# A change to a kernel

A Trainium2 kernel in raw Bass. Each change is traced through the code before it is run; then its result is given, and at the end why.

## The inputs

From the reference program:

~~~python
kernel_name = 'mk_seq_preln_d4_jaxref_r8_28ea6c'
~~~

The reference program's inputs, by name, type and shape:

~~~text
L0_attn_x: float32 [8, 256, 128]
L0_attn_Wq: float32 [128, 128]
L0_attn_Wv: float32 [128, 128]
L0_attn_Wo: float32 [128, 128]
L0_attn_Wg: float32 [128, 128]
L0_attn_beta: float32 [16]
L0_attn_ln_gamma: float32 [128]
L0_attn_ln_beta: float32 [128]
L0_ffn_Wg: float32 [128, 8]
L0_ffn_W1: float32 [8, 128, 512]
L0_ffn_b1: float32 [8, 512]
L0_ffn_W2: float32 [8, 512, 128]
L0_ffn_b2: float32 [8, 128]
L1_attn_wqk: float32 [128, 128]
L1_attn_bqk: float32 [128]
L1_attn_gamma: float32 [2, 128]
L1_attn_beta: float32 [2, 128]
L1_attn_wv: float32 [128, 128]
L1_attn_bv: float32 [128]
L1_attn_rel_bias: float32 [32]
L1_ffn_Wr: float32 [128, 8]
L1_ffn_br: float32 [8]
L1_ffn_W1: float32 [8, 128, 512]
L1_ffn_W2: float32 [8, 512, 128]
L2_attn_omega_raw: float32 [128]
L2_attn_B_weight: float32 [128, 128]
L2_ffn_w12: float32 [8, 256, 128]
L2_ffn_w3: float32 [8, 128, 128]
L2_ffn_shared_w1: float32 [512, 128]
L2_ffn_shared_w2: float32 [512, 128]
L2_ffn_shared_w3: float32 [128, 512]
L2_ffn_router_w: float32 [8, 128]
L2_ffn_expert_bias: float32 [8]
L3_attn_qkv_w: float32 [384, 128]
L3_attn_qkv_b: float32 [384]
L3_attn_proj_w: float32 [128, 128]
L3_attn_proj_b: float32 [128]
L3_ffn_W1: float32 [8, 128, 512]
L3_ffn_b1: float32 [8, 512]
L3_ffn_W2: float32 [8, 512, 128]
L3_ffn_b2: float32 [8, 128]
L3_ffn_Wr: float32 [128, 8]
L3_ffn_br: float32 [8]
~~~

## The kernel

This version passes the check below. Parts that the changes do not touch are left out, as marked.

~~~python
from contextlib import ExitStack
import math
import numpy as np
import concourse.bass as bass
from concourse import mybir
F32 = mybir.dt.float32
BF16 = mybir.dt.bfloat16
I32 = mybir.dt.int32
ALU = mybir.AluOpType
ACT = mybir.ActivationFunctionType
AX = mybir.AxisListType
P = 128
D = 128
NB, L = 8, 256
T = NB * L
NTILE = T // P
CH = 512
NCH = T // CH
TPC = CH // P
E = 8
FF = 512
# ... lines 22 to 24 left out
HEADS, HD = 16, 8
# ... lines 26 to 32 left out
MU, STD = math.sqrt(0.5), math.sqrt(0.25 * math.pi)
TINY = 1e-30
STAGES = 8
def rope_tables():
    inv = 1.0 / 10000.0 ** (np.arange(0, HD, 2, dtype=np.float32) / HD)
    ang = np.arange(L, dtype=np.float32)[None, :] * np.concatenate([inv, inv]).astype(np.float32)[:, None]
    cos, sin = (np.tile(f(ang).astype(np.float32), (HEADS, 1)) for f in (np.cos, np.sin))
    scale = np.float32(HD ** -0.5)
    return np.ascontiguousarray(np.stack([-cos * scale, -sin * scale, cos, sin], axis=1))
# ... lines 42 to 57 left out
def build(nc, a, out):
    ctx = ExitStack()
    def sb(name, shape, dt=F32):
        return ctx.enter_context(nc.sbuf_tensor(name, shape, dt))
    sems = {}
    def S(name):
        if name not in sems:
            sems[name] = ctx.enter_context(nc.semaphore(name))
        return sems[name]
    with ctx:
        x_sb = sb("x_sb", [P, NTILE, D])
        xn = sb("xn", [P, NTILE, D])
# ... lines 70 to 73 left out
        ident = sb("ident", [P, P])
        ones = sb("ones", [P, P])
        before = sb("before", [P, P])
# ... lines 77 to 79 left out
        psum = ctx.enter_context(nc.psum_tensor("psum", [P, 8, CH], F32))
# ... lines 81 to 84 left out
        state = sb("state", [P, CH])
        lam_col = sb("lam_col", [P, 4])
        lam = sb("lam", [P, L])
# ... lines 88 to 90 left out
        cols1 = sb("cols1", [P, 5])
        bv1 = sb("bv1", [P, D])
        table = sb("table", [NBUCKET, 1])
        table_all = sb("table_all", [NBUCKET, P])
        bucket = sb("bucket", [NBUCKET, BIASW])
        bias_row = sb("bias_row", [P, BIASW])
        rel = sb("rel", [P, L])
        causal = sb("causal", [P, P])
        att = sb("att", [P, 3, 2, 3 * P])
        att_z, att_g, att_r = (att[:, z] for z in range(3))
        w_b2 = sb("w_b2", [P, D])
        om = sb("om", [P, 8])
        wave = sb("wave", [P, 2, 8])
        w1_a = sb("w1_a", [P, E, FF])
        w2_a = sb("w2_a", [P, E, KF, D])
        w1_b = sb("w1_b", [P, E, FF])
        w2_b = sb("w2_b", [P, E, KF, D])
        b1_all = sb("b1_all", [P, E, FF])
        b2_all = sb("b2_all", [P, E, D])
        b1_cols = sb("b1_cols", [P, KF, E])
        idle = att[:].rearrange("p z u t -> p (z u t)")[:, 0:2 * KF * P].rearrange("p (k d) -> p k d", d=P)
        wave_a = w1_b[:].rearrange("p e f -> p (e f)")[:, 0:NB * 3 * P].rearrange("p (b t) -> p b t", b=NB)
        wave_b = w2_b[:].rearrange("p e k d -> p (e k d)")[:, 0:NB * 3 * P].rearrange("p (b t) -> p b t", b=NB)
        q_slab = w1_b[:].rearrange("p e f -> p (e f)").bitcast(BF16).rearrange("p (u h t) -> p u h t", u=2, h=HEADS)
        k_slab = w2_b[:].rearrange("p e k d -> p (e k d)").bitcast(BF16).rearrange("p (u h t) -> p u h t", u=2, h=HEADS)
        q_parts = [buf[:].bitcast(BF16)[:, T * z:T * (z + 1)] for buf, z in ((buf_a, 0), (buf_a, 1), (buf_b, 0))]
        k_parts = [buf[:].bitcast(BF16)[:, T * z:T * (z + 1)] for buf, z in ((buf_b, 1), (buf_c, 0), (buf_c, 1))]
        w5 = sb("w5", [P, E * 3 * P + 3 * FF])
        w12 = w5[:, 0:E * 2 * P].rearrange("p (e h) -> p e h", e=E)
# ... lines 120 to 127 stand in the diff
        own6 = own6[:, 4 * L:4 * L + 8 * D]
        w_qkv, w_rot = own6[:, 0:3 * D], own6[:, 3 * D:5 * D]
        bv6, pb6, w_p6 = (own6[:, z * D:(z + 1) * D] for z in (5, 6, 7))
# ... lines 131 to 138 stand in the diff
        thr = sb("thr", [P, NTILE])
        tile_no = sb("tile_no", [1, 40])
        rt = sb("rt", [P, 24, E * NTILE])
        rs = sb("rs", [P, 24, NTILE])
        slot = sb("slot", [P, 2, NTILE], I32)
        eid_f = sb("eid_f", [1, 40, E])
        eid_s = sb("eid_s", [1, 40])
        eid = sb("eid", [1, 40], I32)
        xs = sb("xs", [P, 4, D])
        xst = sb("xst", [P, 2, P])
# ... lines 149 to 154 stand in the diff
        sorted_x = nc.dram_tensor("sorted_x", [40 * P, D], F32, kind="Internal").ap()
        sorted_y = nc.dram_tensor("sorted_y", [40 * P, D], F32, kind="Internal").ap()
        def bank(n, lo=0, hi=CH):
            return psum[:, n, lo:hi]
        def tile_cols(i):
            return slice(i * P, (i + 1) * P)
        def chunk_cols(c):
            return slice(c * CH, (c + 1) * CH)
        def em(r):
            return rt[:, r, :].rearrange("p (e i) -> p e i", e=E)
        def by_tile(r):
            return rt[:, r, :].rearrange("p (e i) -> p i e", e=E)
        def over_e(ap):
            return ap.rearrange("p (o i) -> p o i", o=1).to_broadcast([P, E, NTILE])
        def over_i(ap):
            return ap.rearrange("p (e o) -> p e o", o=1).to_broadcast([P, E, NTILE])
        def x_rows(i):
            return x_sb[:, i, :]
        def x_chunk(c):
            return x_sb[:, TPC * c:TPC * (c + 1), :].rearrange("p i d -> p (i d)")
        x_flat = a["L0_attn_x"].rearrange("b l d -> (b l) d").rearrange("(i p) d -> p i d", p=P)
        out_flat = out.rearrange("b l d -> (b l) d").rearrange("(i p) d -> p i d", p=P)
        block = ctx.enter_context(nc.Block())
        class Chain:
            def __init__(self, eng, name):
                self.eng, self.sem, self.n = eng, S(name), 0
            def __call__(self, ins):
                ins.then_inc(self.sem, 1)
                self.n += 1
# ... lines 184 to 190 left out
        moe_cfg = {
            1: dict(k=2, w1=w1_a, w2=w2_a, bias=True, act=ACT.Relu, r=0),
            3: dict(k=1, w1=w1_b, w2=w2_b, bias=False, act=ACT.Gelu, r=1),
            7: dict(k=1, w1=w1_a, w2=w2_a, bias=True, act=ACT.Relu, r=3),
# ... lines 195 to 198 left out
        def sp_moe(sp, n):
            nt, t0 = moe_tiles(moe_cfg[n]["k"]), moe_cfg[n]["t0"]
            def load(j, u):
                sp.dma_start(xs[:, u, :], sorted_x[bass.ds(j * P, P), :]).then_inc(S(f"xs_in{u}"), 16)
            def store(j, u):
                sp.wait_ge(S("moe_y_sb"), j + (t0 + 1))
                sp.dma_start(sorted_y[bass.ds(j * P, P), :], ys[:, u, :]).then_inc(S(f"y_out{u}"), 16)
# ... lines 206 to 214 left out
        def sp_block6(sp):
            def leave(c):
                for name, parts, dram in (("q6", q_parts, q_dram), ("k6", k_parts, k_dram)):
                    sp.wait_ge(S(name), c + 1)
                    for part in range(3):
                        sp.dma_start(dram[part, :, chunk_cols(c)], parts[part][:, chunk_cols(c)]).then_inc(S("qk_out"), 16)
            def load(s, u):
                for slab, dram, terms in ((q_slab, q_dram, Q_TERMS), (k_slab, k_dram, K_TERMS)):
                    for t, part in enumerate(terms):
                        sp.dma_start(slab[HD * t:HD * (t + 1), u, :, :],
                                     dram[part][:, bass.ds(s * L, L)].rearrange("(h d) t -> d h t", d=HD))\
                            .then_inc(S(f"slab_in{u}"), 16)
            leave(0)
# ... lines 228 to 231 left out
            for c in range(1, NCH):
                leave(c)
            sp.wait_ge(S("qk_out"), 16 * 6 * NCH)
            with sp.Fori(1, NB // 2) as g:
                for u in range(2):
                    sp.wait_ge(S("s6"), g * (2 * HEADS) - (1 - u) * HEADS)
                    load(g * 2 + u, u)
        @block.sync
        def _(sp):
# ... lines 241 to 251 left out
            for n, name in ((1, "L1_ffn_br"), (2, "L2_ffn_expert_bias"), (3, "L3_ffn_br")):
                sp.dma_start(rbias[n][:], a[name].rearrange("(o e) -> o e", o=1).to_broadcast([P, E]))\
# ... lines 254 to 256 left out
            sp.dma_start(b1_all[:], a["L0_ffn_b1"].rearrange("(o e) f -> o e f", o=1).to_broadcast([P, E, FF]))\
                .then_inc(S("w_moe1_in"), 16)
            sp.dma_start(b2_all[:], a["L0_ffn_b2"].rearrange("(o e) f -> o e f", o=1).to_broadcast([P, E, D]))\
# ... lines 260 to 265 left out
            sp.dma_start(bv1[:], a["L1_attn_bv"].rearrange("(o d) -> o d", o=1).to_broadcast([P, D])).then_inc(S("w2_in"), 16)
# ... lines 267 to 272 left out
            for dst, name in ((w12[:], "L2_ffn_w12T"), (w3[:], "L2_ffn_w3T"), (w_s1[:], "L2_ffn_shared_w1T"),
                              (w_s2[:], "L2_ffn_shared_w2T"),
                              (w_s3[:], a["L2_ffn_shared_w3T"].rearrange("(k p) d -> p k d", p=P))):
                sp.dma_start(dst, a[name] if isinstance(name, str) else name).then_inc(S("w5_in"), 16)
# ... lines 277 to 281 left out
            if STAGES > 2:
# ... lines 283 to 286 left out
                sp.dma_start(rel[:], skew[:, 0:L]).then_inc(S("rel_in"), 16)
            if STAGES > 1:
                sp_moe(sp, 1)
                for dst, src in ((w1_a[:], a["L3_ffn_W1"].rearrange("e p f -> p e f")),
                                 (w2_a[:], a["L3_ffn_W2"].rearrange("e (k p) d -> p e k d", p=P)),
                                 (b1_all[:], a["L3_ffn_b1"].rearrange("(o e) f -> o e f", o=1).to_broadcast([P, E, FF])),
                                 (b2_all[:], a["L3_ffn_b2"].rearrange("(o e) d -> o e d", o=1).to_broadcast([P, E, D])),
# ... lines 294 to 297 left out
            if STAGES > 6:
                sp.wait_ge(S("offsets"), 1)
                for dst, src in ((w_qkv, a["L3_attn_qkv_wT"]), (b_qk[:], a["L3_attn_qkv_bT"]), (pair_turn[:], a["const_pair"]),
                                 (rope, a["const_rope"]),
                                 (bv6, a["L3_attn_qkv_b"][2 * D:3 * D].rearrange("(o d) -> o d", o=1).to_broadcast([P, D])),
                                 (pb6, a["L3_attn_proj_b"].rearrange("(o d) -> o d", o=1).to_broadcast([P, D])),
# ... lines 304 to 313 left out
        def pool_moe(gp, n):
            cfg = moe_cfg[n]
            for k in range(cfg["k"]):
                gp.wait_ge(S(f"slots{n}"), k + 1)
                for i in range(NTILE):
                    gp.indirect_dma_start(
                        out=sorted_x[:, :], out_offset=bass.IndirectOffsetOnAxis(ap=slot[:, k, i:i + 1], axis=0),
                        in_=xn[:, i, :], in_offset=None).then_inc(S(f"scattered{n}"), 16)
# ... lines 322 to 324 left out
            for i in range(NTILE):
                for k in range(cfg["k"]):
                    dst = (buf_a, buf_b)[k]
                    gp.indirect_dma_start(
                        out=dst[:, tile_cols(i)], out_offset=None, in_=sorted_y[:, :],
                        in_offset=bass.IndirectOffsetOnAxis(ap=slot[:, k, i:i + 1], axis=0))\
                        .then_inc(S(f"back{i // TPC}"), 16)
        def pool_block6(gp):
            gp.wait_ge(S("x_done4"), NCH)
            gp.memset(q_slab.rearrange("p u h t -> p (u h t)"), 0.0).then_inc(S("slab_zero"), 1)
            gp.memset(k_slab.rearrange("p u h t -> p (u h t)"), 0.0).then_inc(S("slab_zero"), 1)
        @block.gpsimd
        def _(gp):
            gp.memset(ident[:], 0.0).then_inc(S("consts"), 1)
# ... lines 339 to 341 left out
            gp.affine_select(out=ident[:], in_=ident[:], compare_op=ALU.not_equal, fill=1.0, base=0,
# ... lines 343 to 353 left out
            gp.dma_start(lam_col[:, 0:1], a["L0_attn_beta"].rearrange("(h o) -> h o", o=1).to_broadcast([RH, D // RH]))\
# ... lines 355 to 367 left out
        def act_xt(act, n, c):
            act.wait_ge(S("xt_ps"), NCH * n + c + 1)
            act.activation(xt[:, chunk_cols(c)], bank(c % 2), ACT.Copy).then_inc(S("xt"), 1)
        def act_block0(act):
# ... lines 372 to 375 left out
            def ret_rows(c):
                act.wait_ge(S("ret_ps"), c + 1)
                act.activation(buf_c[:, chunk_cols(c)], bank(5), ACT.Copy).then_inc(S("ret_rows"), 1)
# ... lines 379 to 388 left out
            for c in range(NCH):
                act.wait_ge(S("rn_ps"), c + 1)
                act.activation(buf_b[:, chunk_cols(c)], bank(c % 2), ACT.Identity, scale=gb[:, 0:1], bias=gb[:, 1:2])\
                    .then_inc(S("rn"), 1)
        def act_moe(act, n):
# ... lines 394 to 398 left out
            if n == 1:
                act.wait_ge(S("gap1"), 1)
                act.activation(rs[:, 11, :], rs[:, 10, :], ACT.Exp).then_inc(S("gap_exp1"), 1)
# ... lines 402 to 404 left out
            def rows(j, u):
                act.wait_ge(S("moe_xst_ps"), j + (t0 + 1))
                if not (isinstance(j, int) and j < 2):
                    act.wait_ge(S("moe_h_ps"), j + (t0 - 1))
                act.activation(xst[:, u, :], bank(u, 0, P), ACT.Copy).then_inc(S("moe_xst"), 1)
            def hidden(j, u):
                act.wait_ge(S("moe_ht_ps"), j + (t0 + 1))
                if not (isinstance(j, int) and j < 2):
                    act.wait_ge(S("moe_y_ps"), j + (t0 - 1))
                act.activation(hidt[:, u, :], bank(4 + u), cfg["act"]).then_inc(S("moe_ht"), 1)
# ... lines 415 to 426 left out
        def act_block2(act):
            act_norm(act, 2)
            def qk(c):
# ... lines 430 to 432 left out
                act.activation(hid[:, c % 2, :], bank(2 + c % 2), ACT.Silu, bias=cols1[:, 0:1]).then_inc(S("qk2"), 1)
            def values(c):
                act.wait_ge(S("v_lin2"), c + 1)
                act.activation(buf_c[:, chunk_cols(c)], hidt[:, c % 2, :], ACT.Silu).then_inc(S("v2"), 1)
# ... lines 437 to 444 left out
            for b in range(NB):
# ... lines 446 to 449 left out
        def act_block4(act):
            act.activation(om[:, 1:2], om[:, 0:1], ACT.Abs).then_inc(S("abs4"), 1)
            act.wait_ge(S("abs4"), 1)
            act.activation(om[:, 2:3], om[:, 1:2], ACT.Exp, scale=-1.0).then_inc(S("exp4"), 1)
            act.wait_ge(S("exp4"), 1)
            act.activation(om[:, 3:4], om[:, 2:3], ACT.Ln, bias=1.0).then_inc(S("ln4"), 1)
            act_norm(act, 4)
            act_xt(act, 4, 0)
            for c in range(NCH):
# ... lines 459 to 463 left out
                act.activation(wave_a[:, 2 * c:2 * c + 2, P:], bank(2 + c % 2).rearrange("p (b t) -> p b t", t=L),
                               ACT.Copy, scale=float(np.float32(DT) ** 2)).then_inc(S("force4"), 1)
        def act_proj6(act):
            for c in range(NCH):
                act.wait_ge(S("ot_ps6"), c + 1)
                act.activation(buf_a[:, chunk_cols(c)], bank(c % 2), ACT.Copy).then_inc(S("ot6"), 1)
        def act_block5(act):
            act_norm(act, 5)
            for c in range(NCH):
                act_xt(act, 5, c)
            act.wait_ge(S("logit_ps"), 3)
            act.activation(em(0), bank(2, 0, NTILE * E).rearrange("p (i e) -> p e i", e=E), ACT.Sigmoid)\
                .then_inc(S("scores5"), 1)
            def chunk(c):
                for m in range(UNITS):
                    n, u = UNITS * c + m, m % 2
                    if not (isinstance(c, int) and n < 2):
                        act.wait_ge(S("h5"), n - 1)
                    act.wait_ge(S("up5"), n + 1)
                    act.activation(hid[:, u, :], bank(u), ACT.Silu).then_inc(S("silu5"), 1)
            chunk(0)
            with act.Fori(1, NCH) as c:
                chunk(c)
        def act_block6(act):
            act_norm(act, 6)
            act_xt(act, 6, 0)
            for c in range(NCH):
                if c + 1 < NCH:
                    act_xt(act, 6, c + 1)
                for src, part, ready, done in ((hid, 0, "f6", "p0_6"), (hidt, 1, "r6", "p1_6")):
                    for z, parts in enumerate((q_parts, k_parts)):
                        act.wait_ge(S(ready), 2 * c + z + 1)
                        act.activation(parts[part][:, chunk_cols(c)], src[:, z, :], ACT.Copy).then_inc(S(done), 1)
            def steps(g, first=False):
# ... lines 498 to 521 stand in the diff
            act.activation(lam_col[:, 1:2], lam_col[:, 0:1], ACT.Exp, scale=-math.log(2.0)).then_inc(S("lam_exp"), 1)
            act_block0(act)
            if STAGES > 1:
                act_moe(act, 1)
            if STAGES > 2:
                act_block2(act)
            if STAGES > 3:
                act_moe(act, 3)
            if STAGES > 4:
                act_block4(act)
            if STAGES > 5:
                act_block5(act)
            if STAGES > 6:
                act_block6(act)
                act_proj6(act)
            if STAGES > 7:
                act_moe(act, 7)
        def pe_xt(pe, n, c):
            pe.wait_ge(S("xn"), NTILE * n + TPC * (c + 1))
            if c >= 2:
                pe.wait_ge(S("xt"), NCH * n + c - 1)
            for j in range(TPC):
                last = pe.transpose(bank(c % 2, j * P, (j + 1) * P), xn[:, TPC * c + j, :], ident[:])
            last.then_inc(S("xt_ps"), 1)
        def pe_block0(pe):
            pe.wait_ge(S("w0_in"), 16 * 6)
            def project(c):
                pe.wait_ge(S("xt"), NCH * 0 + c + 1)
                for w, b, used, done in ((w_v, 3, "state", "v_ps"), (w_q, 2, "ret", "q_ps"), (w_g, 4, "gate", "g_ps")):
                    if c >= 1:
                        pe.wait_ge(S(used), 2 * c if used == "state" else c)
                    pe.matmul(bank(b), w[:], xt[:, chunk_cols(c)], start=True, stop=True).then_inc(S(done), 1)
            def turn(c):
# ... lines 555 to 557 left out
                for j in range(TPC):
                    last = pe.transpose(bank(5, j * P, (j + 1) * P), buf_b[:, tile_cols(TPC * c + j)], ident[:])
# ... lines 560 to 568 left out
            def turn_back(c):
# ... lines 570 to 572 left out
                for j in range(TPC):
                    last = pe.transpose(bank(c % 2, j * P, (j + 1) * P), xn[:, TPC * c + j, :], ident[:])
# ... lines 575 to 597 left out
        def pe_moe(pe, n):
# ... lines 599 to 607 left out
            def turn_rows(g, u4, u):
                pe.wait_ge(S(f"xs_in{u4}"), g * 16 + (t0 * 4 + 16))
                pe.transpose(bank(u, 0, P), xs[:, u4, :], ident[:]).then_inc(S("moe_xst_ps"), 1)
            def up(j, u):
                e = pe.value_load(eid[0:1, bass.ds(j, 1)], min_val=0, max_val=E - 1)
                pe.wait_ge(S("moe_xst"), j + (t0 + 1))
                pe.matmul(bank(2 + u), xst[:, u, :], w1[:, bass.ds(e, 1), :], start=True, stop=True)\
                    .then_inc(S("moe_h_ps"), 1)
            def turn_hidden(j, u):
                pe.wait_ge(S("moe_h"), j + (t0 + 1))
                if not (isinstance(j, int) and j < 2):
                    pe.wait_ge(S("moe_ht"), j + (t0 - 1))
                for k in range(KF):
                    last = pe.transpose(bank(4 + u, k * P, (k + 1) * P), hid[:, u, k * P:(k + 1) * P], ident[:])
                last.then_inc(S("moe_ht_ps"), 1)
            def down(j, u):
                e = pe.value_load(eid[0:1, bass.ds(j, 1)], min_val=0, max_val=E - 1)
                if not (isinstance(j, int) and j < 2):
                    pe.wait_ge(S("moe_y_sb"), j + (t0 - 1))
                pe.wait_ge(S("moe_ht"), j + (t0 + 1))
                for k in range(KF):
                    last = pe.matmul(bank(6 + u, 0, D), hidt[:, u, k * P:(k + 1) * P], w2[:, bass.ds(e, 1), k, :],
# ... lines 630 to 650 left out
        def pe_block2(pe):
# ... lines 652 to 665 left out
            def scores(b):
# ... lines 667 to 669 left out
                t0 = b * L
                pe.matmul(bank(6 + b % 2, 0, L), buf_b[:, t0:t0 + P], buf_a[:, t0:t0 + L], start=True, stop=True)
                pe.matmul(bank(6 + b % 2, L, L + P), buf_b[:, t0 + P:t0 + L], buf_a[:, t0 + P:t0 + L],
                          start=True, stop=True).then_inc(S("s_ps2"), 1)
            scores(0)
            for b in range(NB):
                if b + 1 < NB:
# ... lines 677 to 687 left out
        def pe_block4(pe):
# ... lines 689 to 696 left out
            for c in range(NCH):
                pe.wait_ge(S("solved4"), c // 2 + 1)
                for j in range(TPC):
                    b, h = 2 * c + j // 2, j % 2
                    last = pe.transpose(bank(4 + c, j * P, (j + 1) * P), wave_b[:, b, (1 + h) * P:(2 + h) * P], ident[:])
                last.then_inc(S("v_ps4"), 1)
        def pe_block5(pe):
# ... lines 704 to 706 left out
            def up(c, m):
                n, u = UNITS * c + m, m % 2
                if not (isinstance(c, int) and n < 2):
# ... lines 710 to 712 left out
                rhs = xt[:, bass.ds(c * CH, CH)]
                pe.matmul(bank(u), wa, rhs, start=True, stop=True)
                pe.matmul(bank(4 + u), wb, rhs, start=True, stop=True).then_inc(S("up5"), 1)
            def down(c, m):
                n, u, e = UNITS * c + m, m % 2, m - KF
                first = isinstance(c, int) and c == 0
                if m == 0 and not first:
# ... lines 720 to 723 left out
                for j in range(TPC):
                    if m < KF:
                        last = pe.matmul(bank(3, j * P, (j + 1) * P), hidt[:, u, tile_cols(j)], w_s3[:, m, :],
                                         start=(m == 0 and j == 0), stop=(m == KF - 1), skip_group_check=True)
                    else:
                        last = pe.matmul(bank(6 + e % 2, j * P, (j + 1) * P), hidt[:, u, tile_cols(j)], w3[:, e, :],
# ... lines 730 to 742 left out
            for e in range(E):
                pe.wait_ge(S("idle"), e + 1)
                for k in range(KF):
                    last = pe.matmul(bank(6 + e // 4, (e % 4) * P, (e % 4 + 1) * P), idle[:, (e % 2) * KF + k, :],
                                     w2_a[:, e, k, :], start=(k == 0), stop=(k == KF - 1))
                last.then_inc(S("idle_ps"), 1)
        def pe_block6(pe):
            pe.wait_ge(S("w_rot"), 2)
            pe.wait_ge(S("w6_in"), 16 * 7)
            pe.matmul(bank(7, 0, 2), pair_turn[:], b_qk[:, 0:2], start=True, stop=True).then_inc(S("b_rot_ps"), 1)
            pe_xt(pe, 6, 0)
            for c in range(NCH):
                if c + 1 < NCH:
                    pe_xt(pe, 6, c + 1)
                pe.wait_ge(S("xt"), NCH * 6 + c + 1)
                for b, w, free in ((2, w_qkv[:, 0:D], 0), (3, w_rot[:, 0:D], 0),
                                   (4, w_qkv[:, D:2 * D], 1), (5, w_rot[:, D:2 * D], 1)):
                    if c >= 1:
                        pe.wait_ge(S("f6"), 2 * c - 1 + free)
                    pe.matmul(bank(b), w, xt[:, chunk_cols(c)], start=True, stop=True).then_inc(S("qk_ps6"), 1)
                if c >= 1:
                    pe.wait_ge(S("v6"), c)
                for j in range(TPC):
                    last = pe.matmul(bank(6, j * P, (j + 1) * P), xt[:, tile_cols(TPC * c + j)], w_qkv[:, 2 * D:3 * D],
                                     start=True, stop=True)
                last.then_inc(S("v_ps6"), 1)
            pe.wait_ge(S("v6"), NCH)
            def score(g, i, skip=False):
                g, i = (g + 1, i - 2 * HEADS) if i >= 2 * HEADS else (g, i)
# ... lines 772 to 781 stand in the diff
                g, i = (g + 1, i - 2 * HEADS) if i >= 2 * HEADS else (g, i)
                n = g * (2 * HEADS) + i
                pe.wait_ge(S("exp6"), n + 1)
                if not (isinstance(n, int) and n < 2):
# ... lines 786 to 839 stand in the diff
                    last = pe.transpose(bank(c % 2, j * P, (j + 1) * P), xn[:, TPC * c + j, :], ident[:])
                last.then_inc(S("ot_ps6"), 1)
                pe.wait_ge(S("ot6"), c + 1)
                if c >= 2:
                    pe.wait_ge(S("x_done6"), c - 1)
                for j in range(TPC):
                    last = pe.matmul(bank(2 + c % 2, j * P, (j + 1) * P), buf_a[:, tile_cols(TPC * c + j)], w_p6,
                                     start=True, stop=True)
                last.then_inc(S("proj_ps6"), 1)
        @block.tensor
        def _(pe):
            pe.wait_ge(S("consts"), 8)
            if STAGES > 2:
                pe_rel_bias(pe)
            pe_block0(pe)
            if STAGES > 1:
                pe_moe(pe, 1)
            if STAGES > 2:
                pe_block2(pe)
            if STAGES > 3:
                pe_moe(pe, 3)
            if STAGES > 4:
                pe_block4(pe)
            if STAGES > 6:
                pe_offsets(pe)
            if STAGES > 5:
                pe_block5(pe)
            if STAGES > 6:
                pe_block6(pe)
# ... lines 869 to 874 left out
        def dve_var(v, ch, n, st, tag="x"):
# ... lines 876 to 886 left out
            ch.link(v.reciprocal(lnt[:, 5, :], lnt[:, 7, :]))
        def dve_norm(v, ch, n, src, done):
            for i in range(NTILE):
                v.tensor_scalar(xn[:, i, :], src(i), lnt[:, 0, i:i + 1], lnt[:, 5, i:i + 1], ALU.subtract, ALU.mult)\
                    .then_inc(S(done), 1)
        def dve_block0(v, ch):
# ... lines 893 to 897 left out
            for r in range(L // P):
# ... lines 899 to 903 left out
            dve_norm(v, ch, 0, x_rows, "xn")
            for c in range(NCH):
# ... lines 906 to 908 left out
                for s in range(CH // L):
                    v.tensor_tensor_scan(state[:, s * L:(s + 1) * L], lam[:],
                                         bank(3, s * L, (s + 1) * L), 0.0, ALU.mult, ALU.add).then_inc(S("state"), 1)
# ... lines 912 to 934 left out
        def dve_choose(v, ch, logits, best, top, one_hot):
            ch.link(v.tensor_reduce(rs[:, best, :], by_tile(logits), AX.X, ALU.max))
            ch.link(v.tensor_tensor(em(6), em(logits), over_e(rs[:, best, :]), ALU.is_equal))
            ch.link(v.tensor_tensor(em(6), em(6), over_i(desc[:]), ALU.mult))
            ch.link(v.tensor_reduce(rs[:, top, :], by_tile(6), AX.X, ALU.max))
            ch.link(v.tensor_tensor(em(one_hot), over_i(desc[:]), over_e(rs[:, top, :]), ALU.is_equal))
        def dve_slots(v, ch, n, k):
# ... lines 942 to 945 left out
            ch.link(v.tensor_reduce(rs[:, 4, 0:E], counts.rearrange("p (e i) -> p e i", e=E), AX.X, ALU.add))
# ... lines 947 to 949 left out
            ch.link(v.tensor_reduce(rs[:, 6, 0:E], em(9), AX.X, ALU.add))
            ch.link(v.tensor_tensor_scan(rs[:, 7, 0:E], ones[:, 0:E], rs[:, 6, 0:E], 0.0, ALU.mult, ALU.add))
            ch(v.tensor_tensor(rs[:, 8, 0:E], rs[:, 7, 0:E], rs[:, 6, 0:E], ALU.subtract))
            ends = rs[0:1, 7, 0:E].rearrange("p (o e) -> p o e", o=1).to_broadcast([1, nt, E])
            nos = tile_no[:, 0:nt].rearrange("p (j o) -> p j o", o=1).to_broadcast([1, nt, E])
            ch.link(v.tensor_tensor(eid_f[:, 0:nt, :], ends, nos, ALU.is_le))
            ch.link(v.tensor_reduce(eid_s[:, 0:nt], eid_f[:, 0:nt, :], AX.X, ALU.add))
# ... lines 957 to 962 left out
            for c in range(k):
                ch.link(v.tensor_tensor(rt[:, 8, :], rt[:, 9, :], rt[:, 1 + c, :] if k > 1 else rt[:, 3, :], ALU.mult))
                ch.link(v.tensor_reduce(rs[:, 13, :], by_tile(8), AX.X, ALU.add))
# ... lines 966 to 968 left out
        def dve_moe(v, ch, n):
# ... lines 970 to 972 left out
            dve_norm(v, ch, n, x_rows, "xn")
# ... lines 974 to 994 left out
            if n == 1:
                v.wait_ge(S("gap_exp1"), 1)
                ch.link(v.tensor_scalar(rs[:, 12, :], rs[:, 11, :], 1.0, None, ALU.add))
                ch.link(v.reciprocal(rs[:, 14, :], rs[:, 12, :]))
                ch.link(v.tensor_tensor(rs[:, 15, :], rs[:, 11, :], rs[:, 14, :], ALU.mult))
            def hidden(j, u):
                if cfg["bias"]:
                    e = v.value_load(eid[0:1, bass.ds(j, 1)], min_val=0, max_val=E - 1)
                if not (isinstance(j, int) and j < 2):
                    v.wait_ge(S("moe_ht_ps"), j + (t0 - 1))
                v.wait_ge(S("moe_h_ps"), j + (t0 + 1))
                if cfg["bias"]:
                    ins = v.tensor_tensor(hid[:, u, :], bank(2 + u), b1_all[:, bass.ds(e, 1), :], ALU.add)
                else:
                    ins = v.tensor_copy(hid[:, u, :], bank(2 + u))
                ins.then_inc(S("moe_h"), 1)
            def result(g, j, u4):
                if cfg["bias"]:
                    e = v.value_load(eid[0:1, bass.ds(j, 1)], min_val=0, max_val=E - 1)
                if not isinstance(g, int) or g > 0:
                    v.wait_ge(S(f"y_out{u4}"), g * 16 + t0 * 4)
                v.wait_ge(S("moe_y_ps"), j + (t0 + 1))
                if cfg["bias"]:
                    ins = v.tensor_tensor(ys[:, u4, :], bank(6 + u4 % 2, 0, D), b2_all[:, bass.ds(e, 1), :], ALU.add)
# ... lines 1019 to 1031 left out
            for c in range(NCH):
                v.wait_ge(S(f"back{c}"), 16 * TPC * (k0 + k))
                for kk in range(k):
                    for i in range(TPC * c, TPC * (c + 1)):
                        back = (buf_a, buf_b)[kk][:, tile_cols(i)]
                        if n == 7:
                            ch(v.tensor_tensor(x_sb[:, i, :], x_sb[:, i, :], back, ALU.add))
                        else:
                            ch(v.scalar_tensor_tensor(out=x_sb[:, i, :], in0=back, scalar=rs[:, 14 + kk, i:i + 1],
# ... lines 1041 to 1052 left out
        def dve_block2(v, ch):
            dve_var(v, ch, 2, stats)
            dve_norm(v, ch, 2, x_rows, "xn")
            for c in range(NCH):
# ... lines 1057 to 1059 left out
                v.tensor_tensor(hidt[:, c % 2, :].rearrange("p (i d) -> p i d", d=D),
                                bank(4 + c % 2).rearrange("p (i d) -> p i d", d=D),
                                bv1[:].rearrange("p (o d) -> p o d", o=1).to_broadcast([P, TPC, D]), ALU.add)\
                    .then_inc(S("v_lin2"), 1)
                v.wait_ge(S("qk2"), c + 1)
                v.tensor_scalar(buf_a[:, chunk_cols(c)], hid[:, c % 2, :], cols1[:, 1:2], cols1[:, 3:4], ALU.mult, ALU.add)\
                    .then_inc(S("k2_q"), 1)
                v.wait_ge(S("k2_q"), c + 1)
                v.tensor_scalar(buf_b[:, chunk_cols(c)], hid[:, c % 2, :], cols1[:, 2:3], cols1[:, 4:5], ALU.mult, ALU.add)\
                    .then_inc(S("k2"), 1)
            v.wait_ge(S("rel_in"), 16)
            def zed(b):
# ... lines 1072 to 1075 left out
                scale = 1.0 / L / STD
                ch(v.scalar_tensor_tensor(out=att_z[:, u, 0:L], in0=bank(6 + u, 0, L), scalar=scale, in1=rel[:],
                                          op0=ALU.mult, op1=ALU.add))
                ch.link(v.scalar_tensor_tensor(out=att_z[:, u, L:L + P], in0=bank(6 + u, L, L + P), scalar=scale,
# ... lines 1080 to 1082 left out
                ch.link(v.reciprocal(att_r[:, u, :], att_z[:, u, :]))
                ch.link(v.tensor_tensor(att_r[:, u, 0:P], att_r[:, u, 0:P], causal[:], ALU.mult))
                ch.link(v.tensor_tensor(att_r[:, u, L:L + P], att_r[:, u, L:L + P], causal[:], ALU.mult))
# ... lines 1086 to 1099 left out
            for b in range(NB):
                if b + 1 < NB:
# ... lines 1102 to 1104 left out
        def dve_block4(v, ch):
# ... lines 1106 to 1118 left out
            dve_norm(v, ch, 4, x_rows, "xn")
            src, dst = wave_a, wave_b
            NH = NB // 2
# ... lines 1122 to 1125 left out
            for k in range(7):
                s_ = 1 << k
                two_c = wave[:, 1, k:k + 1]
                for part in range(2):
                    for h in range(2):
                        q = slice(NH * h, NH * (h + 1))
# ... lines 1132 to 1143 left out
            for h in range(2):
                q = slice(NH * h, NH * (h + 1))
# ... lines 1146 to 1154 left out
        def dve_offsets(v, ch):
# ... lines 1156 to 1167 left out
            by_expert = psum[:, 6:8, :].rearrange("p b (e d) -> p d (b e)", e=4)
            ch(v.tensor_reduce(total, by_expert, AX.X, ALU.add))
            ch(v.tensor_reduce(idle[:, 1, :], b2_all[:].rearrange("p e d -> p d e"), AX.X, ALU.add))
            ch.wait()
            ch.link(v.tensor_tensor(idle[:, 2, :], total, idle[:, 1, :], ALU.add))
            for half in range(2):
                ch(v.tensor_tensor(b2_all[:, 4 * half:4 * half + 4, :],
                                   idle[:, 2:3, :].to_broadcast([P, 4, D]),
                                   bank(6 + half).rearrange("p (e d) -> p e d", e=4), ALU.subtract))
            ch.wait()
            v.sem_inc(S("offsets"), 1)
        def dve_block5(v, ch):
            dve_var(v, ch, 5, stats)
            dve_norm(v, ch, 5, x_rows, "xn")
# ... lines 1182 to 1188 left out
            def product(c, m):
                n, u = c * UNITS + m, m % 2
                v.wait_ge(S("silu5"), n + 1)
                if not (isinstance(n, int) and n < 2):
                    v.wait_ge(S("down5"), n - 1)
                v.tensor_tensor(hidt[:, u, :], hid[:, u, :], bank(4 + u), ALU.mult).then_inc(S("h5"), 1)
            def add(c, m):
                n = c * UNITS + m
                v.wait_ge(S("down5"), n + 1)
                if not (isinstance(c, int) and c == 0 and m < KF):
                    v.wait_ge(S("acc5"), c * (E + 1) + (m - KF + 1 if m >= KF else 0))
                rows = x_sb[:, bass.ds(c * TPC, TPC), :]
# ... lines 1201 to 1205 left out
                for j in range(TPC):
                    row = x_sb[:, bass.ds(c * TPC + j, 1), :].rearrange("p o d -> p (o d)")
                    last = v.scalar_tensor_tensor(out=row, in0=bank(6 + e % 2, j * P, (j + 1) * P),
                                                  scalar=rt[:, 10, bass.ds(c * TPC + (e * NTILE + j), 1)],
# ... lines 1210 to 1224 left out
        def dve_block6(v, ch):
# ... lines 1226 to 1231 left out
            dve_norm(v, ch, 6, x_rows, "xn")
            v.wait_ge(S("b_rot_ps"), 1)
            v.tensor_copy(b_rot[:], bank(7, 0, 2)).then_inc(S("b_rot"), 1)
            v.wait_ge(S("b_rot"), 1)
            both = [P, 2, L]
            def two(ap):
                return ap.rearrange("p (b t) -> p b t", t=L)
            for c in range(NCH):
                for z in range(2):
                    v.wait_ge(S("qk_ps6"), 4 * c + 2 * z + 2)
                    cos, sin = (rope[:, 2 * z + y:2 * z + y + 1, :].to_broadcast(both) for y in range(2))
                    ch(v.scalar_tensor_tensor(out=two(hid[:, z, :]), in0=two(bank(2 + 2 * z)), scalar=b_qk[:, z:z + 1],
                                              in1=cos, op0=ALU.add, op1=ALU.mult))
                    ch.link(v.scalar_tensor_tensor(out=two(hidt[:, z, :]), in0=two(bank(3 + 2 * z)),
                                                   scalar=b_rot[:, z:z + 1], in1=sin, op0=ALU.add, op1=ALU.mult))
                    v.tensor_tensor(hid[:, z, :], hid[:, z, :], hidt[:, z, :], ALU.add).then_inc(S("f6"), 1)
                for z, parts in enumerate((q_parts, k_parts)):
                    v.wait_ge(S("f6"), 2 * c + z + 1)
                    v.wait_ge(S("p0_6"), 2 * c + z + 1)
                    v.tensor_tensor(hidt[:, z, :], hid[:, z, :], parts[0][:, chunk_cols(c)], ALU.subtract)\
                        .then_inc(S("r6"), 1)
                v.wait_ge(S("v_ps6"), c + 1)
                v.wait_ge(S("xt_ps"), 6 * NCH + c + 1)
                v.tensor_tensor(xn[:, TPC * c:TPC * (c + 1), :],
                                bank(6).rearrange("p (i d) -> p i d", d=D),
                                bv6.rearrange("p (o d) -> p o d", o=1).to_broadcast([P, TPC, D]), ALU.add)\
                    .then_inc(S("v6"), 1)
                for z, (parts, done) in enumerate(((q_parts, "q6"), (k_parts, "k6"))):
                    v.wait_ge(S("r6"), 2 * c + z + 1)
                    v.wait_ge(S("p1_6"), 2 * c + z + 1)
                    v.tensor_tensor(parts[2][:, chunk_cols(c)], hidt[:, z, :], parts[1][:, chunk_cols(c)], ALU.subtract)\
# ... lines 1263 to 1270 stand in the diff
                s = g * 2 + u
                if not (isinstance(s, int) and s < 2):
                    v.wait_ge(S("pv6"), s * HEADS - HEADS)
                for t in range(2):
                    last = v.tensor_scalar(v_seq[:, u, t, :, 0:HD],
                                           xn[:, bass.ds(s * 2 + t, 1), :].rearrange("p o (h d) -> p (o h) d", h=HEADS),
                                           ones[:, 0:1], None, ALU.mult)
                last.then_inc(S("v_seq6"), 1)
# ... lines 1279 to 1317 stand in the diff
                        values(g, 1)
            steps(0)
# ... lines 1320 to 1326 stand in the diff
                rows = x_sb[:, TPC * c:TPC * (c + 1), :]
                v.tensor_tensor(rows, rows, pb6.rearrange("p (o d) -> p o d", o=1).to_broadcast([P, TPC, D]), ALU.add)\
                    .then_inc(S("x_done6"), 1)
                v.wait_ge(S("x_done6"), c + 1)
                dve_stats(v, ch, 7, c, stats, x_rows)
        @block.vector
        def _(v):
            ch = Chain(v, "dve_steps")
            if STAGES > 2:
                dve_rel_bias(v, ch)
            dve_block0(v, ch)
            if STAGES > 1:
                dve_moe(v, ch, 1)
            if STAGES > 2:
                dve_block2(v, ch)
            if STAGES > 3:
                dve_moe(v, ch, 3)
            if STAGES > 4:
                dve_block4(v, ch)
            if STAGES > 6:
                dve_offsets(v, ch)
            if STAGES > 5:
                dve_block5(v, ch)
            if STAGES > 6:
                dve_block6(v, ch)
            if STAGES > 7:
                dve_moe(v, ch, 7)
_SHAPE = (NB, L, D)
_T = {"L0_attn_Wq", "L0_attn_Wv", "L0_attn_Wg", "L0_attn_Wo", "L2_ffn_router_w", "L2_attn_B_weight",
      "L1_attn_gamma", "L1_attn_beta", "L2_ffn_shared_w1", "L2_ffn_shared_w2", "L2_ffn_shared_w3",
# ... lines 1357 to 1361 left out
    data.update(const_bucket=bucket_rows(), const_pair=pair_matrix(), const_rope=rope_tables())
# ... lines 1363 to 1378 left out
~~~

## The check

Each version is built for the chip and then run in the instruction-level simulator with its race detector on. The run must end, and the outputs must be finite and agree with the reference within bounds. A version can fail by a data race, a semaphore race, a deadlock, NaN or inf, wrong values, a read of memory that it has not written, or a refusal by the build. The simulator fills memory that was never written with NaN and refuses most reads of bytes that still belong to an earlier tile.

## Change 1, to the kernel above

~~~diff
--- before.py
+++ after.py
@@ -120,8 +120,8 @@
         w3 = w5[:, E * 2 * P:E * 3 * P].rearrange("p (e d) -> p e d", e=E)
         w_s1, w_s2 = (w5[:, E * 3 * P + z * FF:E * 3 * P + (z + 1) * FF] for z in range(2))
         w_s3 = w5[:, E * 3 * P + 2 * FF:].rearrange("p (k d) -> p k d", k=KF)
-        probs, probs_t = (w5[:, z * 2 * CH:(z + 1) * 2 * CH].rearrange("p (u t) -> p u t", u=2) for z in range(2))
-        heads_t = w5[:, 4 * CH:6 * CH].rearrange("p (z t) -> p z t", z=2)
+        probs_t = w5[:, 0:2 * CH].rearrange("p (u t) -> p u t", u=2)
+        heads_t = w5[:, 4 * CH:6 * CH].rearrange("p (z t) -> p z t", z=4)
         v_seq = w5[:, 6 * CH:6 * CH + 4 * HEADS * (HD + 1)].rearrange("p (u t h d) -> p u t h d", u=2, t=2, h=HEADS)
         own6 = att[:].rearrange("p z u t -> p (z u t)")
         rope = own6[:, 0:4 * L].rearrange("p (z t) -> p z t", z=4)
@@ -131,8 +131,8 @@
         b_qk = sb("b_qk", [P, 3])
         b_rot = sb("b_rot", [P, 2])
         pair_turn = sb("pair_turn", [P, P])
-        low = sb("low", [P, 2, 2])
-        inv_sum = sb("inv_sum", [P, 2, HEADS])
+        low = sb("low", [P, 4, 2])
+        inv_sum = sb("inv_sum", [P, HEADS])
         wr = [sb(f"wr{n}", [P, E]) for n in range(4)]
         rbias = [None] + [sb(f"rbias{n}", [P, E]) for n in (1, 2, 3)]
         desc = sb("desc", [P, E])
@@ -149,6 +149,8 @@
         hid = sb("hid", [P, 2, FF])
         hidt = sb("hidt", [P, 2, FF])
         ys = sb("ys", [P, 4, D])
+        def probs(i):
+            return (hid, hidt)[i // 2 % 2][:, i % 2, :]
         q_dram = nc.dram_tensor("q_dram", [3, D, T], BF16, kind="Internal").ap()
         k_dram = nc.dram_tensor("k_dram", [3, D, T], BF16, kind="Internal").ap()
         bias_dram = nc.dram_tensor("bias_dram", [P * BIASW], F32, kind="Internal").ap()
@@ -498,24 +500,25 @@
                 for i in range(2 * HEADS):
                     n = g * (2 * HEADS) + i
                     act.wait_ge(S("low6"), n + 1)
-                    if not (first and i < 2):
-                        act.wait_ge(S("t6"), n - 1)
+                    if not (first and i < 4):
+                        act.wait_ge(S("t6"), n - 3)
                     for t in range(2):
-                        last = act.activation(probs[:, i % 2, t * L:(t + 1) * L], bank(i % 2, t * L, (t + 1) * L), ACT.Exp,
-                                              scale=-1.0, bias=low[:, i % 2, t:t + 1])
+                        last = act.activation(probs(i)[:, t * L:(t + 1) * L], bank(i % 4, t * L, (t + 1) * L), ACT.Exp,
+                                              scale=-1.0, bias=low[:, i % 4, t:t + 1])
                     last.then_inc(S("exp6"), 1)
-                    if i % 8 == 2 and not (first and i == 2):
-                        s = g * 2 + (i - 10) // (2 * 8) if i > 2 else g * 2 - 1
-                        evac(s, (i // 8 + 1) % 2, n - 2)
-            def evac(s, half, heads):
+                    if i % 4 == 3 and not (first and i == 3):
+                        z = (i - 7) // 4
+                        leave(g * 2 + z // 4, z % 4, n - 3)
+            def leave(s, group, heads):
                 act.wait_ge(S("pv6"), heads)
                 if not (isinstance(s, int) and s < 1):
-                    act.wait_ge(S("tok6"), s)
-                act.activation(heads_t[:, half, :], bank(4 + half), ACT.Copy).then_inc(S("heads6"), 1)
+                    act.wait_ge(S("tok6"), s * 2 + (group // 2 - 1))
+                act.activation(heads_t[:, group, :], bank(4, (group % 2) * L, (group % 2 + 1) * L), ACT.Copy)\
+                    .then_inc(S("heads6"), 1)
             steps(0, first=True)
             with act.Fori(1, NB // 2) as g:
                 steps(g)
-            evac(NB - 1, 1, NB * HEADS)
+            leave(NB - 1, 3, NB * HEADS)
         @block.scalar
         def _(act):
             act.wait_ge(S("lam_in"), 16)
@@ -772,10 +775,10 @@
                 n, u, h = g * (2 * HEADS) + i, i // HEADS, i % HEADS
                 if h == 0:
                     pe.wait_ge(S(f"slab_in{u}"), g * (16 * 12) + 16 * 12)
-                if not (isinstance(n, int) and n < 2):
-                    pe.wait_ge(S("exp6"), n - 1)
+                if not (isinstance(n, int) and n < 4):
+                    pe.wait_ge(S("exp6"), n - 3)
                 for t in range(2):
-                    last = pe.matmul(bank(i % 2, t * L, (t + 1) * L), q_slab[:, u, h, t * P:(t + 1) * P], k_slab[:, u, h, :],
+                    last = pe.matmul(bank(i % 4, t * L, (t + 1) * L), q_slab[:, u, h, t * P:(t + 1) * P], k_slab[:, u, h, :],
                                      start=True, stop=True)
                 last.then_inc(S("s6"), 1)
             def turn(g, i):
@@ -786,54 +789,54 @@
                     pe.wait_ge(S("pt6"), n - 1)
                 for t in range(2):
                     for kt in range(2):
-                        last = pe.transpose(bank(2 + i % 2, kt * L + t * P, kt * L + (t + 1) * P),
-                                            probs[:, i % 2, t * L + kt * P:t * L + (kt + 1) * P], ident[:])
+                        last = pe.transpose(bank(6 + i % 2, kt * L + t * P, kt * L + (t + 1) * P),
+                                            probs(i)[:, t * L + kt * P:t * L + (kt + 1) * P], ident[:])
                 last.then_inc(S("t6"), 1)
             def weigh(g, i):
                 n, u, h = g * (2 * HEADS) + i, i // HEADS, i % HEADS
                 s = g * 2 + u
                 if h == 0:
                     pe.wait_ge(S("v_seq6"), s + 1)
-                if h % 8 == 0 and not (isinstance(s, int) and s == 0):
-                    pe.wait_ge(S("heads6"), s * 2 - 1 + h // 8)
+                if h % 4 == 0 and not (isinstance(s, int) and s == 0 and h < 8):
+                    pe.wait_ge(S("heads6"), s * 4 + (h // 4 - 1))
                 pe.wait_ge(S("pt6"), n + 1)
                 for kt in range(2):
-                    last = pe.matmul(psum[32 * (h % 4):32 * (h % 4) + HD + 1, 4 + h // 8,
+                    last = pe.matmul(psum[32 * (h % 4):32 * (h % 4) + HD + 1, 4,
                                           (h // 4 % 2) * L:(h // 4 % 2 + 1) * L],
                                      v_seq[:, u, kt, h, :], probs_t[:, i % 2, kt * L:(kt + 1) * L],
                                      start=(kt == 0), stop=(kt == 1), tile_position=(0, 32 * (h % 4)))
                 last.then_inc(S("pv6"), 1)
-            def back(s):
-                pe.wait_ge(S("heads6"), s * 2 + 2)
-                if not (isinstance(s, int) and s < 1):
-                    pe.wait_ge(S("o6"), s)
+            def back(s, half):
+                pe.wait_ge(S("heads6"), s * 4 + (2 * half + 2))
+                if not (isinstance(s, int) and s < 1 and half == 0):
+                    pe.wait_ge(S("o6"), s * 2 + half)
                 for t in range(2):
-                    for g4 in range(4):
-                        last = pe.transpose(bank(6 + t, g4 * P, (g4 + 1) * P),
-                                            heads_t[:, g4 // 2, (g4 % 2) * L + t * P:(g4 % 2) * L + (t + 1) * P], ident[:])
+                    for z in range(2):
+                        last = pe.transpose(bank(5, (2 * t + z) * P, (2 * t + z + 1) * P),
+                                            heads_t[:, 2 * half + z, t * P:(t + 1) * P], ident[:])
                 last.then_inc(S("tok6"), 1)
-            pe.wait_ge(S("clear6"), 2)
+            pe.wait_ge(S("clear6"), 1)
             score(0, 0)
             score(0, 1)
+            score(0, 2)
             turn(0, 0)
             def steps(g, last=False):
                 for i in range(2 * HEADS):
-                    if not (last and i + 2 >= 2 * HEADS):
-                        score(g, i + 2)
+                    if not (last and i + 3 >= 2 * HEADS):
+                        score(g, i + 3)
                     if not (last and i + 1 >= 2 * HEADS):
                         turn(g, i + 1)
                     weigh(g, i)
-                    if i == 5 and not (isinstance(g, int) and g == 0):
-                        back(g * 2 - 1)
-                    if i == HEADS + 5:
-                        back(g * 2)
+                    if i % 8 == 3 and not (isinstance(g, int) and g == 0 and i == 3):
+                        z = (i - 11) // 8
+                        back(g * 2 + z // 2, z % 2)
             steps(0)
             with pe.Fori(1, NB // 2 - 1) as g:
                 steps(g)
             steps(NB // 2 - 1, last=True)
-            back(NB - 1)
-            for c in range(NCH):
-                pe.wait_ge(S("o6"), 2 * c + 2)
+            back(NB - 1, 1)
+            for c in range(NCH):
+                pe.wait_ge(S("o6"), 4 * c + 4)
                 if c >= 2:
                     pe.wait_ge(S("ot6"), c - 1)
                 for j in range(TPC):
@@ -1263,8 +1266,7 @@
                         .then_inc(S(done), 1)
                     v.wait_ge(S(done), c + 1)
             v.wait_ge(S("v6"), NCH)
-            for z in range(2):
-                v.memset(bank(4 + z), 0.0).then_inc(S("clear6"), 1)
+            v.memset(bank(4), 0.0).then_inc(S("clear6"), 1)
             v.memset(v_seq.rearrange("p u t h d -> p (u t h d)"), 1.0).then_inc(S("v_ones"), 1)
             v.wait_ge(S("v_ones"), 1)
             def values(g, u):
@@ -1279,39 +1281,41 @@
             def lows(g, i):
                 g, i = (g + 1, i - 2 * HEADS) if i >= 2 * HEADS else (g, i)
                 n = g * (2 * HEADS) + i
-                if not (isinstance(n, int) and n < 2):
-                    v.wait_ge(S("exp6"), n - 1)
+                if not (isinstance(n, int) and n < 4):
+                    v.wait_ge(S("exp6"), n - 3)
                 v.wait_ge(S("s6"), n + 1)
-                v.tensor_reduce(low[:, i % 2, :], bank(i % 2).rearrange("p (t k) -> p t k", t=2), AX.X, ALU.min)\
+                v.tensor_reduce(low[:, i % 4, :], bank(i % 4).rearrange("p (t k) -> p t k", t=2), AX.X, ALU.min)\
                     .then_inc(S("low6"), 1)
             def weights(g, i):
                 n = g * (2 * HEADS) + i
                 v.wait_ge(S("t6"), n + 1)
                 if not (isinstance(n, int) and n < 2):
                     v.wait_ge(S("pv6"), n - 1)
-                v.tensor_copy(probs_t[:, i % 2, :], bank(2 + i % 2)).then_inc(S("pt6"), 1)
-            def divide(s):
-                v.wait_ge(S("tok6"), s + 1)
-                v.reciprocal(inv_sum[:], psum[:, 6:8, HD::32]).then_inc(S("inv6"), 1)
-                v.wait_ge(S("inv6"), s + 1)
+                v.tensor_copy(probs_t[:, i % 2, :], bank(6 + i % 2)).then_inc(S("pt6"), 1)
+            def divide(s, half):
+                v.wait_ge(S("tok6"), s * 2 + (half + 1))
+                v.reciprocal(inv_sum[:], bank(5)[:, HD::32]).then_inc(S("inv6"), 1)
+                v.wait_ge(S("inv6"), s * 2 + (half + 1))
                 for t in range(2):
-                    last = v.tensor_tensor(xn[:, bass.ds(s * 2 + t, 1), :].rearrange("p o (h d) -> p (o h) d", h=HEADS),
-                                           bank(6 + t).rearrange("p (h z) -> p h z", z=32)[:, :, 0:HD],
-                                           inv_sum[:, t, :].rearrange("p (h o) -> p h o", o=1).to_broadcast([P, HEADS, HD]),
-                                           ALU.mult)
+                    cols = slice(half * D // 2, (half + 1) * D // 2)
+                    h = HEADS // 2
+                    last = v.tensor_tensor(
+                        xn[:, bass.ds(s * 2 + t, 1), cols].rearrange("p o (h d) -> p (o h) d", h=h),
+                        bank(5, 2 * t * P, 2 * (t + 1) * P).rearrange("p (h z) -> p h z", z=32)[:, :, 0:HD],
+                        inv_sum[:, t * h:(t + 1) * h].rearrange("p (h o) -> p h o", o=1).to_broadcast([P, h, HD]), ALU.mult)
                 last.then_inc(S("o6"), 1)
             values(0, 0)
             values(0, 1)
             lows(0, 0)
+            lows(0, 1)
             def steps(g, last=False):
                 for i in range(2 * HEADS):
-                    if not (last and i + 1 >= 2 * HEADS):
-                        lows(g, i + 1)
+                    if not (last and i + 2 >= 2 * HEADS):
+                        lows(g, i + 2)
                     weights(g, i)
-                    if i == 6 and not (isinstance(g, int) and g == 0):
-                        divide(g * 2 - 1)
-                    if i == HEADS + 6:
-                        divide(g * 2)
+                    if i % 8 == 4 and not (isinstance(g, int) and g == 0 and i == 4):
+                        z = (i - 12) // 8
+                        divide(g * 2 + z // 2, z % 2)
                     if i == HEADS + 1 and not last:
                         values(g + 1, 0)
                     if i == 1 and not (isinstance(g, int) and g == 0):
@@ -1320,7 +1324,7 @@
             with v.Fori(1, NB // 2 - 1) as g:
                 steps(g)
             steps(NB // 2 - 1, last=True)
-            divide(NB - 1)
+            divide(NB - 1, 1)
             for c in range(NCH):
                 v.wait_ge(S("proj_ps6"), c + 1)
                 ch.link(v.tensor_tensor(x_chunk(c), x_chunk(c), bank(2 + c % 2), ALU.add))
~~~

### Trace

1. The hunks, in order.
 - Views: `probs` leaves w5. `probs_t` is w5 columns 0 to 2*CH, formerly 2*CH to 4*CH. `heads_t` keeps columns 4*CH to 6*CH but splits with z=4 (256 columns each).
 - `low` becomes [P,4,2]; `inv_sum` becomes [P,HEADS].
 - `probs(i)` now lives in `hid`/`hidt`, four slots.
 - ACT steps: score banks 0-3 with lag 4; `evac` becomes `leave`, four groups per sequence, from bank 4 halves.
 - PE: `score` on bank i%4; `turn` into banks 6/7; `weigh` into bank 4 only; `back` into bank 5 per half; `clear6` wait 1; lead of three scores; the final `o6` wait is 4*c+4.
 - DVE: one memset of bank 4; `lows` leads by two; `weights` reads 6+i%2; `divide` works per half from bank 5.

2. Shapes. `probs_t[:, i % 2, :]` is 512 columns and its write copies a 512-column bank. `heads_t` is 1024 columns as 4 x 256; `leave` writes 256 from `bank(4, 0..256)` or `bank(4, 256..512)`. `bank(5)[:, HD::32]` takes columns 8, 40, ..., 488: 16 values into `inv_sum` [P,16]. `probs(i)`: i=0,1 hid slots 0,1; i=2,3 hidt slots 0,1; 512 columns each. 32 is a multiple of 4, so slots match across trips. `xn[:, ds, cols]` with cols 64 wide splits into 8 x 8, and (p o) (h d) merges o of size 1. The bank 5 slice of 256 columns gives h=8, z=32. All agree.

3. Lag of the score banks. `score` n waits `exp6 >= n-3`, so head n-4 has been exponentiated; ACT's exp of n-4 waited `low6 >= n-3`, so DVE's read of that bank is finished too. `lows` n waits `exp6 >= n-3` before rewriting `low[:, n%4]`: exp n-4 has read it. `lows` waits `s6 >= n+1`. The exp of n waits `t6 >= n-3`: turn n-4 has read probs slot n%4. Closed by those three waits.

4. Are `hid`/`hidt` free at the first exp? Their earlier users are block 6's f6/r6 work. ACT itself reads hid and hidt for p0_6/p1_6. DVE's last read of hidt is the parts[2] subtraction, incrementing `q6`/`k6`; DVE then waits `done >= c+1` before going on, and `low6` follows on DVE. ACT's exp waits `low6`, so all DVE accesses are done. ACT's own reads of hidt incremented p1_6, which DVE waited on. Closed.

5. Banks 2-5 were block 6's q/k projection, bank 6 the v projection, bank 7 the b_rot product. First `score(0,2)` writes bank 2 and `score(0,3)` bank 3. PE waits `v6 >= NCH` before the scores. `v6` for the last c is issued on DVE after both f6 instructions of that c, and the r6 instructions waited `f6 >= 2c+2`, so the bank 2-5 reads completed before v6 was issued. Banks 0/1 were `xt` banks: the last ACT read incremented `xt`, which PE waited on. Bank 6: v6. Bank 7: `b_rot` read was waited on by DVE. Bank 4 memset on DVE comes after `v6 >= NCH`, and PE waits `clear6 >= 1`. Closed.

6. Are there bank conflicts in bank 4? Weigh of heads 4-7 writes columns 256-511 in bank 4 while `leave` of group 0 reads columns 0-255, the same bank and all four quadrants. The Trainium skill's PSUM page says any two engines on one bank x quadrant at once collide, even at disjoint columns. So the order must be checked.
 Take s=0. `weigh(0,4)`: h=4; `h % 4 == 0 and not (s==0 and h<8)` gives no heads6 wait. It waits only `pt6 >= 5`. `leave(0,0)` is issued by ACT after exp 7: it waits `pv6 >= 4`, with n=7 giving n-3=4. ACT reads bank 4 when `pv6 >= 4` and exp 7 has been issued.
 PE meanwhile runs weigh 4, 5, 6 and 7 into bank 4 quadrants 0-3.

7. Does anything order weigh 4..7 against `leave(0,0)`? PE order in steps i: score(i+3), turn(i+1), weigh(i). At i=4: score(7), turn(5), weigh(4). Exp 7 needs `low6 >= 8`, hence score 7, issued just before turn 5. `t6 >= 4` is met by turn 3, at i=2. `leave` then needs `pv6 >= 4`, met by weigh 3 at i=3. Weigh 4 needs `pt6 >= 5`, DVE's copy of turn 4, with turn 4 issued at i=3.
 DVE order: i=4 does lows(6), weights(4); i=5 does lows(7), weights(5). So lows(7) is after weights(4), and weigh 4 can run alongside lows(7), before the leave. Weigh 5 needs weights(5), issued on DVE right after lows(7). Exp 7 on ACT starts after lows(7), two activations, then `leave`. Weigh 5, 6, 7: weigh 5 follows the DVE copy; weigh 6 follows turn 6 and weights 6; weigh 7 follows weights 7. Does turn 6 or 7 wait on the leave? Turn 7 waits `exp6 >= 8`, and exp 7 precedes the leave in ACT order, but nothing there waits `heads6`. Score 8 and later wait `exp6 >= n-3`: score 11 waits `exp6 >= 8`. None names `heads6`.
 So weigh 6 and 7 may write bank 4 while `leave(0,0)` reads columns 0-255 of it.

8. Quadrants: `leave` reads all 128 partitions; weigh 6 (h%4=2) writes partitions 64-72, weigh 7 96-104. They share quadrant and bank with the read, at disjoint columns. By bytes there is no overlap; by the bank rule they collide.

9. Does the earlier code have the same pattern? Earlier, `evac` read `bank(4 + half)` while weigh wrote the other bank, and weigh returned to a bank only after `heads6`. So the two-bank arrangement kept engines apart, and the change removes that separation.

10. The later waits. Weigh s=0, h=8: `heads6 >= 0*4+1` is skipped only if h<8, so h=8 waits 1: group 0 gone, columns 0-255 free. h=12 waits 2: group 1 gone. s=1, h=0: 4-1=3, group 2 gone. But at h=8, group 1 (columns 256-511) is being read by `leave(0,1)`, pv6 >= 8 after exp 11, while weigh 8..11 write columns 0-255. The same meeting recurs at every group: byte hazards are closed, bank ones are not.

11. Bank 5: `back` for (s,half) waits `heads6 >= 4s+2half+2` and `o6 >= 2s+half`: the divide before has read bank 5. `divide` waits `tok6 >= 2s+half+1`. `leave` waits `tok6 >= 2s + group//2 - 1`: s=1, group 0 waits 1, back(0,0) done, groups 0,1 reusable; group 2 waits 2. Closed. Banks 6/7: `turn` waits `pt6 >= n-1`, `weights` waits `t6`. Closed.

12. Deadlock. At PE i=11, weigh 11 then back(0,0) needs heads6 >= 2: leave(0,1) after exp 11, which needs score 11 (issued at i=8) and t6 >= 8. Weigh 12 at h=12 waits heads6 >= 2. Weigh 8 waits heads6 >= 1, leave after exp 7. DVE divide at i=12 follows weights 12, which needs turn 12, issued at i=11 before the back. No cycle. `back(g*2+z//2, z%2)` for i=3: z=-1, giving s=2g-1, half 1. At i=27, z=2: s=2g+1, half 0. Correct. Values: `pv6` waits unchanged. The o6 total is 2*NB=16, and the last wait 4*3+4=16. Correct.

13. Weighing up. Views, counts and byte hazards hold. The one open item is bank 4: ACT reads one half of the bank while PE writes the other half in the same quadrants, with no wait between weigh 5-7 and `leave(0,0)`. `leave` starts right after exp 7; weigh 6 needs weights 6, running near the same time, so the meeting is likely, and unordered in any case. The forecast is a PSUM bank conflict, reported as a data race.

Verdict before the run: it fails with a data race (chance of passing: 20 in 100).

### Result

The version failed with a data race.

~~~text
PsumBankConflict: PSUM bank conflict (core 0): Activation READ(psum) and the earlier PE WRITE(psum) both use PSUM bank 4, partitions 0-31, and nothing orders them: the earlier instruction is PE instruction #1348 and engine Activation is only synchronized with PE instructions through #1342.
Prior Instruction I-4475 :  PE Matmult out=[dt.float32@psum_set+2304:[[4096, 9], [1, 256]]] in=[dt.float32@w5_set+256:[[4608, 128], [1, 256]], dt.float32@w5_set+3252:[[4608, 128], [1, 9]]] start_tensor_calc=False stop_tensor_calc=True tile_size=(128, 32) tile_position=(0, 0)  update:S[pv6]++1
Current Instruction I-1478 : ACT Activation wait:S[pv6]>=4 out=[dt.float32@w5_set+2048:[[4608, 128], [1, 256]]] in=[dt.float32@psum_set+2048:[[4096, 128], [1, 256]], 0, 1, 0] func=ActivationFunctionType.Copy  update:S[heads6]++1
~~~

## Trying a fix

Step 7 found it. The PE write at `psum_set+2304`, weights `w5_set+3252`, is head 4's second `weigh` matmul; the Activation read waiting `pv6>=4` is `leave(0, 0)`. The `heads6` wait in `weigh` is one group short; it must count every earlier group, whichever half of bank 4 follows.

~~~diff
--- before.py
+++ after.py
@@ -798,6 +798,6 @@
                 if h == 0:
                     pe.wait_ge(S("v_seq6"), s + 1)
-                if h % 4 == 0 and not (isinstance(s, int) and s == 0 and h < 8):
-                    pe.wait_ge(S("heads6"), s * 4 + (h // 4 - 1))
+                if h % 4 == 0 and not (isinstance(s, int) and s == 0 and h < 4):
+                    pe.wait_ge(S("heads6"), s * 4 + h // 4)
                 pe.wait_ge(S("pt6"), n + 1)
                 for kt in range(2):
~~~

Every group's first `weigh` now follows the previous `leave`, which already follows that group's last `weigh`, so bank 4 alternates. The risk is deadlock: `weigh` of head n waits for a `leave` after exp n+3. Its score is issued earlier in the same PE step, and `lows` n+3 follows only `weights` n and, at some steps, a `divide` whose `back` has been issued. No cycle appears; a hidden second fault remains possible. Chance of passing: 90 in 100.

The patched version passed the check.

The pass bears out that the missing order on bank 4 was the fault and that the stronger `heads6` wait neither deadlocks nor uncovers another fault, though it was not run on a chip. The patch cures it. It gives up the overlap of one group's `weigh` with the previous group's `leave`; the four score banks and the per-half `back` and `divide` stay. No other printed place needs the same mend.

## Why change 1 failed

The decider is the rule on the Trainium skill's PSUM page that two engines may not use one bank and quadrant at once, even at disjoint columns. Before the change, `evac` read `bank(4 + half)` while `weigh` filled the other bank, and `heads6` guarded the return. On a chip the overlap, if met in time, raises `PSUM_COLLISION` and can corrupt the read, by the same page; no run shows it.

The trace in hindsight. The forecast was right, and steps 6 to 8 decided it. Steps 7 and 13 leave `weigh(0, 4)` out of the meeting: the reported write belongs to it, and nothing orders it against `leave(0, 0)` either. Step 12's "`pv6` waits unchanged" holds for `values` and `weights`; it cannot be read to take in `leave`, which waits in its loop for `n - 3` where `evac` waited for `n - 2`. Step 9 names correctly what kept the engines apart. The failing run reports the first group only; the patched version passes with the wait applied at every group, as step 10's recurrence calls for.

To carry over. When a change makes two engines use one PSUM bank, check that waits order every access of the one against every access of the other on the same 32-partition quadrant, reads and writes alike and whatever columns they touch.
